# A change to a kernel

A Trainium2 kernel in raw Bass. Each change is traced through the code before it is run; then its result is given, and at the end why.

## The inputs

From the reference program:

~~~python
kernel_name = 'mk_gnn_resnorm_d4_gnn_r8_f2c5f4'
~~~

The reference program's inputs, by name, type and shape:

~~~text
x: float32 [12500, 64]
src: int32 [200000]
dst: int32 [200000]
edge_attr_64: float32 [200000, 64]
edge_type_8: int32 [200000]
edge_weight: float32 [200000]
L0_gnn_W_self: float32 [64, 64]
L0_gnn_W_neigh: float32 [64, 64]
L0_gnn_bias: float32 [64]
L1_gnn_W1: float32 [64, 64]
L1_gnn_b1: float32 [64]
L1_gnn_W2: float32 [64, 64]
L1_gnn_b2: float32 [64]
L2_gnn_W: float32 [64, 128]
L2_gnn_b: float32 [64]
L2_gnn_gamma: float32 [64]
L2_gnn_beta: float32 [64]
L3_gnn_W_self: float32 [64, 64]
L3_gnn_b_self: float32 [64]
L3_gnn_W: float32 [8, 64, 64]
L3_gnn_att_src: float32 [8, 64]
L3_gnn_att_dst: float32 [8, 64]
L3_gnn_bias: float32 [8, 64]
~~~

## The kernel

This version passes the check below. Parts that the changes do not touch are left out, as marked.

~~~python
import concourse.bass as bass
from concourse import mybir
from contextlib import ExitStack
N, E, D, R = 12500, 200000, 64, 8
P, S = 125, 8
GE = P * S
G = E // GE
Q = 4
IT = G // Q
W = 128
NW = -(-N // W)
NP = NW * W
FW = 32
BT = 7
NB = NW // BT
BC = BT * W
HB = BC // 2
TAIL = N - (NB - 1) * BC
TAIL_TILES, TAIL_ROWS = TAIL // W, TAIL % W
HROW = 72
T = E // P
SG = 100
BIG = 1e37
EPS_LN = 1e-5
WEIGHTS = [("ws65", (65, 64)), ("wn", (64, 64)), ("w1", (64, 64)), ("b1", (64, 1)), ("w2b", (65, 64)),
# ... lines 26 to 28 left out
def program(nc, x, src_p, dst_p, type_p, weight_p, dst_f, type_f, edge_attr, weights, out):
    f32, i32, i16, bf16 = mybir.dt.float32, mybir.dt.int32, mybir.dt.int16, mybir.dt.bfloat16
    ALU, ACT, AX = mybir.AluOpType, mybir.ActivationFunctionType, mybir.AxisListType
    dram = lambda n, s, d=f32: nc.dram_tensor(n, s, d, kind="Internal").ap()
# ... lines 33 to 40 left out
    with ExitStack() as ctx:
        sb = lambda n, s, d=f32: ctx.enter_context(nc.sbuf_tensor(n, s, d))
        ps = lambda n, s: ctx.enter_context(nc.psum_tensor(n, s, f32))
        sem = lambda n: ctx.enter_context(nc.semaphore(n))
        ident, iota = sb("ident", [128, 128]), sb("iota", [128, W])
        fine_col, node_col = sb("fine_col", [128, NP // FW]), sb("node_col", [128, NW])
        rel_col = sb("rel_col", [128, R])
        wt = {n: sb("w_" + n, list(s)) for n, s in WEIGHTS}
        wn66, wj66 = sb("wn66", [D + 2, D + 2]), sb("wj66", [D + 2, D])
        wd65, wself65 = sb("wd65", [65, D]), sb("wself65", [65, D])
        sdw, brow = sb("sdw", [D, 2 * R]), sb("brow", [1, D])
# ... lines 52 to 58 left out
        trip, trip_s = sb("trip", [128, G, S, 3]), sb("trip_s", [128, T, 3])
# ... lines 60 to 70 left out
        xs, xd = sb("xs", [128, 2, BT, D]), sb("xd", [128, 2, BT, D + 1])
        stage, xt = sb("stage", [128, 2, BC]), sb("xt", [65, 2, BC])
        ya, yb, yo = sb("ya", [128, BT, D]), sb("yb", [128, BT, D]), sb("yo", [128, 2, BT, D])
# ... lines 74 to 80 left out
        src_i, type_i, dst_i = [trip_flat.bitcast(i32)[:, k * T:(k + 1) * T] for k in range(3)]
        dstn_i = scan_flat.bitcast(i32)[:, 0:T]
        dst16 = scan_flat[:, 2 * T:2 * T + T // 2].bitcast(i16)
        stat_i = oh[0:SG, :, :, :].rearrange("p a s w -> p (a s w)")[:, 0:2 * GE].bitcast(i32)
        stat_i = stat_i.rearrange("p (a e) -> p a e", a=2)
        self_h = [flat[:, 0:BT * R * D].rearrange("p (t r d) -> p t r d", t=BT, r=R)
                  for flat in (trip[:, :, :, :].rearrange("p g s c -> p (g s c)"),
                               trip_s[:, :, :].rearrange("p t c -> p (t c)"))]
        hst = sum_t[:, 0:2 * BT * R * HROW].rearrange("p (u t r c) -> p u t r c", u=2, t=BT, r=R)
        rtype, brk_f, brk_b, lead, trail, val, fwd = [sum_t[0:P, k * T:(k + 1) * T] for k in range(7)]
        bwd, best, off = [trip_flat[:, k * T:(k + 1) * T] for k in range(3)]
        scan_dst_i, scan_type_i = fwd.bitcast(i32), rtype.bitcast(i32)
        run_row = gat[0:1, :, :, :].rearrange("a q s c -> a (q s c)")[:, 0:P * (2 * R + 2)]\
# ... lines 94 to 98 left out
        p_sum, p_tr = ps("p_sum", [128, 2, 512]), ps("p_tr", [128, 2, 512])
        p_a, p_b = ps("p_a", [128, 2, 512]), ps("p_b", [128, 2, 512])
        p_tr_flat = p_tr[:, :, :].rearrange("p a c -> p (a c)")
# ... lines 102 to 123 left out
        NS = 6
        s_tail = sem("s_tail")
        s_xs = [sem(f"s_xs{u}") for u in range(2)]
        s_xfree = [sem(f"s_xfree{n}") for n in range(NS)]
        s_tr = {n: sem(f"s_tr{n}") for n in (0, 1, 2, 4, 5)}
        s_stage = {n: sem(f"s_stage{n}") for n in (0, 1, 2, 4, 5)}
        s_mid = {n: sem(f"s_mid{n}") for n in (1, 2, 3, 5)}
        s_act = {n: sem(f"s_act{n}") for n in (1, 2, 3, 4)}
        s_mm = [sem(f"s_mm{n}") for n in range(NS)]
        s_sqrt_in, s_sqrt = [{n: sem(f"s_{k}{n}") for n in (0, 1, 3, 5)} for k in ("sqrt_in", "sqrt")]
        s_y = {n: sem(f"s_y{n}") for n in (0, 1, 3, 4, 5)}
        s_yst = [sem(f"s_yst{u}") for u in range(2)]
        s_yfree = {n: sem(f"s_yfree{n}") for n in (0, 1, 3, 4, 5)}
        s_table = sem("s_table")
        s_bn, s_bnr, s_bnc = sem("s_bn"), sem("s_bnr"), sem("s_bnc")
        s_h = [[sem(f"s_h{n}_{k}") for k in range(2)] for n in range(2)]
        s_hc = [[sem(f"s_hc{n}_{k}") for k in range(2)] for n in range(2)]
# ... lines 141 to 147 left out
            def __init__(self, eng, s):
                self.eng, self.s, self.n = eng, s, 0
            def start(self):
                self.eng.sem_clear(self.s)
                self.n = 0
            def add(self, ins):
                ins.then_inc(self.s, 1)
                self.n += 1
            def wait(self):
                self.eng.wait_ge(self.s, self.n)
            def __call__(self, ins):
                self.add(ins)
                self.wait()
        def wait_reg(eng, s, v):
            eng.wait_ge(s, v)
            eng.sem_inc(s_turn, 1)
        def group_windows(eng, table, g):
            v = eng.value_load(win[0:1, table, bass.ds(g, 1)], min_val=0, max_val=(NW * G << 16) - 1)
            return eng.snap((v >> 7) & 511), eng.snap((v & 127) + 1), eng.snap(v >> 16)
        def within(v, most):
            return nc.s_assert_within(v, 0, most, skip_runtime_bounds_check_because=(
                "a group's last window holds its largest dst, which is below N"))
        def two_step(eng, first, second):
            def snap(v):
                return v if isinstance(v, int) else eng.snap(v)
            first(0, 0, 0)
            with eng.Fori(0, NI - 1) as it:
                first(it, 1, snap(it * 2 + 1))
                second(it, 0, snap(it * 2))
                first(snap(it + 1), 0, snap(it * 2 + 2))
                second(it, 1, snap(it * 2 + 1))
            first(NI - 1, 1, NB - 1)
            for u in range(2):
                second(NI - 1, u, NB - 2 + u)
        def rows(table, b):
            return table[bass.ds(b * BC, BC), :].rearrange("(t p) d -> p t d", p=W)
        def of_group(buf, g):
            return buf[:, bass.ds(g, 1), :].rearrange("p a s -> p (a s)")
        def bc(ap, *shape):
            return ap.to_broadcast(list(shape))
        def by_tile(ap, width):
            return bc(ap.unsqueeze(2), P, S, width)
        def nodes(b, width=BC, at=0):
            return bass.ds(b * BC + at, width)
        X = [x, x1_d, x2_d, x2_d, x3_d, x3_d]
        Y = {0: x1_d, 1: x2_d, 3: x3_d, 5: out}
        NI = NB // 2
        stored = {0: 0, 1: 1, 3: 2, 4: 3, 5: 4}
        @block.sync
        def _(sp):
            flat = "p g s -> p (g s)"
            sp.dma_start(stat_i, dst_f.rearrange("(a g e) -> g a e", a=2, g=SG)).then_inc(s_load[0], 16)
            sp.dma_start(dst_i, dst_p.rearrange(flat)).then_inc(s_load[1], 16)
            sp.dma_start(edge_w[:, 0:G, :].rearrange(flat), weight_p.rearrange(flat)).then_inc(s_load[2], 16)
            for q in range(Q):
                sp.dma_start(idx[:, q, :], src_p[:, q, :]).then_inc(s_idx[q], 16)
            sp.dma_start(src_i, src_p.rearrange(flat)).then_inc(s_load[3], 16)
            sp.dma_start(type_i, type_p.rearrange(flat)).then_inc(s_load[4], 16)
            sp.dma_start(dstn_i, dst_f.rearrange("(p t) -> p t", p=P)).then_inc(s_load[5], 16)
            for name, _ in WEIGHTS:
                sp.dma_start(wt[name][:, :], weights[name]).then_inc(s_wload, 16)
            sp.wait_ge(s_prep, 1)
            sp.dma_start(wn66[0:D, 0:D], weights["wn"]).then_inc(s_patch, 16)
            sp.dma_start(wself65[D:D + 1, :], brow[0:1, :]).then_inc(s_patch, 16)
            sp.dma_start(wself65[0:D, :], weights["wself"]).then_inc(s_patch, 16)
            sp.dma_start(wd65[D:D + 1, :], weights["b2"]).then_inc(s_patch, 16)
            sp.wait_ge(s_key, 1)
            sp.dma_start(key_d.rearrange(flat), src_i).then_inc(s_keyst, 16)
            sp.dma_start(dst16_d.rearrange("(p t) -> p t", p=P), dst16).then_inc(s_keyst, 16)
            def refill(n, q, it, source):
                wait_reg(sp, s_free[q], it + (2 + IT * n))
                sp.dma_start(idx[:, q, :], source[:, bass.ds(it * Q + (Q + q), 1), :]
                             .rearrange("p a s -> p (a s)")).then_inc(s_idx[q], 16)
            def first_indices(n, source):
                for q in range(Q):
                    sp.wait_ge(s_free[q], IT * n + 1)
                    sp.dma_start(idx[:, q, :], source[:, q, :]).then_inc(s_idx[q], 16)
            def dense_io(n):
                r0 = (NB - 1) * BC
                def load(u, b):
                    sp.dma_start(xs[:, u, :, :], rows(X[n], b)).then_inc(s_xs[u], 16)
                def load_last():
                    if X[n] is not x:
                        return load(1, NB - 1)
                    sp.dma_start(xs[0:TAIL_ROWS, 1, TAIL_TILES, :], x[r0 + TAIL_TILES * W:N, :])\
                        .then_inc(s_tail, 16)
                    sp.wait_ge(s_tail, 16)
                    sp.dma_start(xs[:, 1, 0:TAIL_TILES, :], x[r0:r0 + TAIL_TILES * W, :]
                                 .rearrange("(t p) d -> p t d", p=W)).then_inc(s_xs[1], 16)
                def store(u, it, b):
                    if n in Y:
                        sp.dma_start(rows(Y[n], b), yo[:, u, :, :]).then_inc(s_yst[u], 16)
                    elif n == 4:
                        sp.dma_start(rel_d[bass.ds(b * BC * R, BC * R), :]
                                     .rearrange("(t p r) c -> p t (r c)", p=W, r=R),
                                     hst[:, u, :, :, :].rearrange("p t r c -> p t (r c)")).then_inc(s_yst[u], 16)
                def store_last():
                    if Y.get(n) is not out:
                        return store(1, NI - 1, NB - 1)
                    sp.dma_start(out[r0:r0 + TAIL_TILES * W, :].rearrange("(t p) d -> p t d", p=W),
                                 yo[:, 1, 0:TAIL_TILES, :]).then_inc(s_yst[1], 16)
                    sp.dma_start(out[r0 + TAIL_TILES * W:N, :], yo[0:TAIL_ROWS, 1, TAIL_TILES, :])\
                        .then_inc(s_tail, 16)
                def turn(it, final):
                    for u in range(2):
                        b = it * 2 + u
                        if n != 2:
                            wait_reg(sp, s_y[n], b + 1)
                            if n == 4:
                                wait_reg(sp, s_act[n], b + 1)
                            store(u, it, b)
                        wait_reg(sp, s_xfree[n], b + 3)
                        if final and u == 1:
                            load_last()
                        else:
                            load(u, b + 2)
                        if n != 2:
                            wait_reg(sp, s_yst[u], it * 16 + 16 * (1 + NI * stored[n]))
                            sp.sem_inc(s_yfree[n], 1)
                if n:
                    sp.wait_ge(s_xfree[n - 1], NB + 2)
                for u in range(2):
                    load(u, u)
                with sp.Fori(0, NI - 2) as it:
# ... lines 272 to 275 left out
                for b in (NB - 2, NB - 1):
                    sp.wait_ge(s_y[n], b + 1)
                    if n == 4:
                        sp.wait_ge(s_act[n], b + 1)
                    if b == NB - 2:
                        store(0, NI - 1, b)
                    else:
                        store_last()
                for u in range(2):
                    sp.wait_ge(s_yst[u], 16 * NI * (1 + stored[n]))
                if n == 5:
                    sp.wait_ge(s_tail, 32)
# ... lines 288 to 312 left out
            def dst_row(u, g):
                sp.dma_start(drow[:, u, :], dst16_d[bass.ds(g * GE, GE)].unsqueeze(0).to_broadcast([128, GE]))\
                    .then_inc(s_drow[u], 16)
# ... lines 316 to 319 left out
            def pass3(it, final):
                for q in range(Q):
                    if not (final and q >= Q - 2):
                        wait_reg(sp, s_drused, it * Q + (q + 1))
                        dst_row(q % 2, it * Q + (q + 2))
                    if not final:
                        refill(3, q, it, key_d)
# ... lines 327 to 330 left out
            sp.dma_start(trip_d.rearrange("(g p e) -> p g e", g=G, p=P),
                         trip[0:P, :, :, :].rearrange("p g s c -> p g (s c)")).then_inc(s_tripd, 16)
            sp.wait_ge(s_tripd, 16)
            sp.dma_start(scan_flat, trip_d.rearrange("(p e) -> p e", p=P)).then_inc(s_scan, 16)
# ... lines 335 to 359 left out
        def _(pool):
            nc.gpsimd.memset(ident[:, :], 0.0).then_inc(s_const, 1)
            pool.wait_ge(s_const, 1)
            exact = dict(allow_small_or_imprecise_dtypes=True)
            nc.gpsimd.affine_select(out=ident[:, :], in_=ident[:, :], compare_op=ALU.not_equal, fill=1.0, base=0,
                                    pattern=[[-1, 128]], channel_multiplier=1).then_inc(s_const, 1)
            nc.gpsimd.iota(iota[:, :], pattern=[[1, W]], base=0, channel_multiplier=0, **exact).then_inc(s_const, 1)
            nc.gpsimd.iota(fine_col[:, :], pattern=[[FW, NP // FW]], base=0, channel_multiplier=0, **exact)\
                .then_inc(s_const, 1)
            nc.gpsimd.iota(node_col[:, :], pattern=[[W, NW]], base=0, channel_multiplier=1, **exact)\
                .then_inc(s_const, 1)
            nc.gpsimd.iota(rel_col[:, :], pattern=[[1, R]], base=0, channel_multiplier=0, **exact).then_inc(s_const, 1)
            def gather_pass(n, table, width):
                with pool.Fori(0, IT) as it:
                    for q in range(Q):
                        wait_reg(pool, s_idx[q], it * 16 + 16 * (1 + IT * n))
                        wait_reg(pool, s_free[q], it + (1 + IT * n))
                        for s in range(S):
                            nc.gpsimd.indirect_dma_start(
                                out=gat[:, q, s, 0:width], out_offset=None, in_=table,
                                in_offset=bass.IndirectOffsetOnAxis(ap=idx[:, q, s:s + 1], axis=0),
                            ).then_inc(s_gat[q], 16)
            gather_pass(0, x, D)
            for n, table in ((1, x1_d), (2, x2_d)):
                pool.wait_ge(s_table, n)
                gather_pass(n, table, D)
            pool.wait_ge(s_table, 4)
            pool.wait_ge(s_keyst, 32)
            gather_pass(3, rel_d, HROW)
            pool.wait_ge(s_alphal, 16)
            with pool.Fori(0, IT) as it:
                for q in range(Q):
                    g = it * Q + q
                    alpha = of_group(edge_w, g)
                    wait_reg(pool, s_group, it * Q + (q + 1))
                    wait_reg(pool, s_held[q], it * 16 + 16)
                    nc.gpsimd.tensor_tensor(msg[:, q % 2, :, 0:D], gat[:, q, :, 0:D], by_tile(alpha, D), ALU.mult)
                    wait_reg(pool, s_oh[4][0], it * Q + (q + 1))
                    nc.gpsimd.tensor_tensor(msg[:, q % 2, :, D:HROW], toh[:, q % 2, :, :], by_tile(alpha, R), ALU.mult)\
                        .then_inc(s_msg, 1)
                    wait_reg(pool, s_msg, it * Q + (2 * G + q + 1))
                    pool.sem_inc(s_free[q], 1)
            with pool.Fori(0, NI) as it:
                for u in range(2):
                    wait_reg(pool, s_self, it * 2 + (u + 1))
                    width = R * D // 2
                    v = self_h[u].rearrange("p t r d -> p t (r d)")
                    for step in range(3):
                        nc.gpsimd.tensor_tensor(v[:, :, 0:width], v[:, :, 0:width], v[:, :, width:2 * width], ALU.add)\
                            .then_inc(s_pch, 1)
                        wait_reg(pool, s_pch, it * 6 + (u * 3 + step + 1))
                        width //= 2
                    pool.sem_inc(s_selfsum, 1)
        @block.scalar
        def _(act):
            def square_root(n, b, k, per):
                wait_reg(act, s_sqrt_in[n], b * per + (k + 1))
                if k == per - 1:
                    nc.scalar.activation(r2[:, :], r2[:, :], ACT.Sqrt, bias=eps_col[:, 0:1], scale=1.0 / D)\
                        .then_inc(s_sqrt[n], 1)
                else:
                    nc.scalar.activation(r1[:, :], r1[:, :], ACT.Sqrt).then_inc(s_sqrt[n], 1)
            act.wait_ge(s_vconst, 2)
            act.wait_ge(s_sum[0], 1)
            def stage_in(n, width):
                def copies(it, u, b):
                    wait_reg(act, s_mm[n], b + 1)
                    nc.scalar.activation(stage[0:width, u, :], sum_t[0:width, nodes(b)], ACT.Copy)
                    wait_reg(act, s_tr[n], b + 1)
                    nc.scalar.activation(xt[0:D, u, :], p_tr_flat[0:D, 0:BC], ACT.Copy).then_inc(s_stage[n], 1)
                return copies
            def roots(n, per):
                def take(it, u, b):
                    for k in range(per):
                        square_root(n, b, k, per)
                return take
# ... lines 436 to 442 left out
            def hidden(it, u, b):
                wait_reg(act, s_mid[1], b + 1)
                for h, bank in ((0, p_a), (1, p_b)):
                    ins = nc.scalar.activation(xt[0:D, u, h * HB:(h + 1) * HB], bank[0:D, u, 0:HB], ACT.Relu,
                                               bias=wt["b1"][:, 0:1])
                ins.then_inc(s_act[1], 1)
            two_step(act, hidden, roots(1, 1))
            with act.Fori(0, NI) as it:
                for u in range(2):
                    b = act.snap(it * 2 + u)
                    wait_reg(act, s_mm[2], b + 1)
                    wait_reg(act, s_tr[2], b + 3)
                    nc.scalar.activation(stage[0:D + 1, u, :], p_tr_flat[0:D + 1, 0:BC], ACT.Copy)\
                        .then_inc(s_stage[2], 1)
            act.wait_ge(s_bn, 1)
            nc.scalar.activation(bnm[:, 2:3], bnm[:, 1:2], ACT.Sqrt, bias=eps_col[0:D, 0:1]).then_inc(s_bnr, 1)
            act.wait_ge(s_bnc, 1)
            def scale_shift(it, u, b):
                wait_reg(act, s_mid[3], b + 1)
                nc.scalar.activation(stage[0:D, u, :], sum_t[0:D, nodes(b)], ACT.Identity,
                                     bias=bnm[:, 4:5], scale=bnm[:, 3:4]).then_inc(s_act[3], 1)
            two_step(act, scale_shift, roots(3, 1))
            act.wait_ge(s_zero, 1)
            with act.Fori(0, NI) as it:
                for u in range(2):
                    b = act.snap(it * 2 + u)
                    wait_reg(act, s_mm[4], b + 1)
                    wait_reg(act, s_tr[4], b + 1)
                    nc.scalar.activation(xt[0:D, u, :], p_tr_flat[0:D, 0:BC], ACT.Copy).then_inc(s_stage[4], 1)
                    wait_reg(act, s_yfree[4], b + 1)
                    for t in range(u, BT, 2):
                        m = (BT * u + t) // 2
                        wait_reg(act, s_h[0][0], it * BT + (m + 1))
                        nc.scalar.activation(hst[:, u, t, :, 0:D],
                                             p_a[:, 0, :].rearrange("p (r d) -> p r d", r=R), ACT.Copy)\
                            .then_inc(s_hc[0][0], 1)
                    wait_reg(act, s_hc[0][0], it * BT + (m + 2))
                    act.sem_inc(s_act[4], 1)
            act.wait_ge(s_zero, 2)
            def free_slot(q, it):
                wait_reg(act, s_scan_copy, it * Q + (q + 1))
                wait_reg(act, s_hest[q], it * 16 + 16)
                act.sem_inc(s_free[q], 1)
            with act.Fori(0, IT) as it:
                for q in range(Q):
# ... lines 488 to 490 left out
                    nc.scalar.activation(trip[0:P, bass.ds(it * Q + q, 1), :, 0].rearrange("p a s -> p (a s)"),
                                         gat[:, q, :, D], ACT.Copy).then_inc(s_scan_copy, 1)
                    if q:
                        free_slot(q - 1, it)
# ... lines 495 to 503 left out
        def _(pe):
# ... lines 505 to 519 left out
            def sum_pass(n, width, ready, lhs):
                with pe.Fori(0, IT) as it:
                    for q in range(Q):
                        _, cnt, cum = group_windows(pe, 0, it * Q + q)
                        ready(it, q)
                        with pe.Fori(0, cnt) as k:
                            for s in range(S):
                                if s % (S // 2) == 0:
                                    pe.wait_ge(s_oh[n][s // (S // 2)], cum + k + 1)
                                ins = nc.tensor.matmul(p_sum[0:width, 0, 0:W], lhs(q, s), oh[:, 0, s, :],
                                                       start=(s == 0), stop=(s == S - 1))
                            ins.then_inc(s_agg[n], 1)
            def transposes(n, width, src):
                for t in range(BT):
                    ins = nc.tensor.transpose(p_tr[0:width, t // 4, (t % 4) * W:(t % 4 + 1) * W], src(t), ident[:, :])
                ins.then_inc(s_tr[n], 1)
            def tile(buf, u, t, k):
                return buf[0:k, u, t * W:(t + 1) * W]
            sum_pass(0, D + 2, lambda it, q: wait_reg(pe, s_msg, it * Q + (q + 1)), lambda q, s: msg[:, q % 2, s, 0:D + 2])
            with pe.Fori(0, NI) as it:
                for u in range(2):
                    b = pe.snap(it * 2 + u)
                    wait_reg(pe, s_xs[u], it * 16 + 16 * (1 + NI * 0))
                    wait_reg(pe, s_stage[0], b + 1)
                    transposes(0, D, lambda t: xs[:, u, t, :])
                    wait_reg(pe, s_stage[0], b + 2)
                    wait_reg(pe, s_xfree[0], b + 1)
                    for t in range(BT):
                        nc.tensor.matmul(p_a[:, u, t * D:(t + 1) * D], tile(xt, u, t, D + 1), wt["ws65"][:, :],
                                         start=True, stop=True)
                        ins = nc.tensor.matmul(p_b[:, u, t * 66:(t + 1) * 66], tile(stage, u, t, 66), wn66[:, :],
                                               start=True, stop=True)
                    ins.then_inc(s_mm[0], 1)
            sum_pass(1, D, lambda it, q: wait_reg(pe, s_msg, it * Q + (G + q + 1)), lambda q, s: msg[:, q % 2, s, 0:D])
            def layer1(it, u, b):
                wait_reg(pe, s_xs[u], it * 16 + 16 * (1 + NI * 1))
                wait_reg(pe, s_stage[1], b + 1)
                transposes(1, D, lambda t: xs[:, u, t, :])
                wait_reg(pe, s_stage[1], b + 2)
                wait_reg(pe, s_xfree[1], b + 1)
                for h, bank in ((0, p_a), (1, p_b)):
                    ins = nc.tensor.matmul(bank[0:D, u, 0:HB], wt["w1"][:, :],
                                           stage[0:D, u, h * HB:(h + 1) * HB], start=True, stop=True)
                ins.then_inc(s_mid[1], 1)
            def layer2(it, u, b):
                wait_reg(pe, s_act[1], b + 1)
                for t in range(BT):
                    ins = nc.tensor.matmul(p_a[:, u, t * D:(t + 1) * D], tile(xt, u, t, D + 1),
                                           wt["w2b"][:, :], start=True, stop=True)
                ins.then_inc(s_mm[1], 1)
            two_step(pe, layer1, layer2)
            sum_pass(2, D, lambda it, q: wait_reg(pe, s_gat[q], it * 128 + 128 * (1 + 2 * IT)),
                     lambda q, s: gat[:, q, s, 0:D])
            pe.wait_ge(s_sum[2], 1)
            with pe.Fori(0, NI) as it:
                for u in range(2):
                    b = pe.snap(it * 2 + u)
                    wait_reg(pe, s_act[2], b + 1)
                    wait_reg(pe, s_stage[2], b + 1)
                    transposes(2, D + 1, lambda t: xd[:, u, t, :])
                    wait_reg(pe, s_stage[2], b + 2)
                    wait_reg(pe, s_mid[2], b + 1)
                    for h, bank in ((0, p_a), (1, p_b)):
                        nc.tensor.matmul(bank[0:D, u, 0:HB], wd65[:, :], stage[0:D + 1, u, h * HB:(h + 1) * HB],
                                         start=True, stop=False)
                        ins = nc.tensor.matmul(bank[0:D, u, 0:HB], wj66[:, :], sum_t[0:D + 2, nodes(b, HB, h * HB)],
                                               start=False, stop=True)
                    ins.then_inc(s_mm[2], 1)
            with pe.Fori(0, NI) as it:
                for u in range(2):
                    b = pe.snap(it * 2 + u)
                    wait_reg(pe, s_mid[3], b + 3)
                    wait_reg(pe, s_xfree[3], b + 1)
                    for t in range(BT):
                        ins = nc.tensor.transpose(p_b[:, u, t * D:(t + 1) * D], tile(xt, u, t, D), ident[0:D, 0:D])
                    ins.then_inc(s_mm[3], 1)
            with pe.Fori(0, NI) as it:
                for u in range(2):
                    b = pe.snap(it * 2 + u)
                    wait_reg(pe, s_xs[u], it * 16 + 16 * (1 + NI * 4))
                    wait_reg(pe, s_stage[4], b + 1)
                    transposes(4, D, lambda t: xs[:, u, t, :])
                    wait_reg(pe, s_stage[4], b + 2)
                    wait_reg(pe, s_xfree[4], b + 1)
                    for t in range(BT):
                        nc.tensor.matmul(p_sum[:, u, t * 16:(t + 1) * 16], tile(xt, u, t, D), sdw[:, :],
                                         start=True, stop=True)
                    for t in range(BT):
                        k, m = (BT * u + t) % 2, (BT * u + t) // 2
                        wait_reg(pe, s_hc[0][k], it * BT + (m + 1))
                        ins = nc.tensor.matmul(p_a[:, k, :], tile(xt, u, t, D), wt["wcat"][:, :],
                                               start=True, stop=True)
                        ins.then_inc(s_h[0][k], 1)
                    wait_reg(pe, s_h[0][k], it * BT + (m + 1))
                    pe.sem_inc(s_mm[4], 1)
            with pe.Fori(0, IT) as it:
                for q in range(Q):
                    first, cnt, cum = group_windows(pe, 1, it * Q + q)
                    with pe.Fori(0, cnt) as k:
                        wait_reg(pe, s_oh[3][0], cum + k + 1)
                        w = within(first + k, NW - 1)
# ... lines 621 to 625 left out
            with pe.Fori(0, IT) as it:
                for q in range(Q):
                    u = q % 2
                    def window(ready):
                        for s in range(S):
                            if s % (S // 2) == 0:
                                ready(s // (S // 2))
                            ins = nc.tensor.matmul(p_sum[0:HROW, u, 0:W], msg[:, u, s, :], oh[:, u, s, :],
                                                   start=(s == 0), stop=(s == S - 1))
                        ins.then_inc(s_agg[4], 1)
                    _, cnt, cum = group_windows(pe, 0, it * Q + q)
                    wait_reg(pe, s_msg, it * Q + (2 * G + q + 1))
                    window(lambda h: wait_reg(pe, s_oh[4][h], it * Q + (q + 1)))
                    with pe.If(cnt > 1):
                        with pe.Fori(1, cnt) as k:
                            window(lambda h: None if h else wait_reg(pe, s_more, cum + k + 1))
            with pe.Fori(0, NI) as it:
                for u in range(2):
                    b = pe.snap(it * 2 + u)
                    wait_reg(pe, s_xs[u], it * 16 + 16 * (1 + NI * 5))
                    wait_reg(pe, s_stage[5], b + 1)
                    transposes(5, D, lambda t: xs[:, u, t, :])
                    wait_reg(pe, s_stage[5], b + 2)
                    wait_reg(pe, s_xfree[5], b + 1)
                    for t in range(BT):
                        nc.tensor.matmul(p_a[:, u, t * D:(t + 1) * D], tile(xt, u, t, D + 1), wself65[:, :],
                                         start=True, stop=True)
                        ins = nc.tensor.matmul(p_b[:, u, t * HROW:(t + 1) * HROW], tile(stage, u, t, HROW),
                                               ident[0:HROW, 0:HROW], start=True, stop=True)
                    ins.then_inc(s_mid[5], 1)
                    for t in range(BT):
                        k, m = (BT * u + t) % 2, (BT * u + t) // 2
                        wait_reg(pe, s_hc[1][k], it * BT + (m + 1))
                        ins = nc.tensor.matmul(p_sum[:, k, :], tile(xt, u, t, D), wt["wcat"][:, :],
                                               start=True, stop=True)
                        ins.then_inc(s_h[1][k], 1)
                    wait_reg(pe, s_h[1][k], it * BT + (m + 1))
                    pe.sem_inc(s_mm[5], 1)
        @block.vector
        def _(dve):
            ch = Chain(dve, s_vch)
            vec = nc.vector
            for q in range(Q):
                dve.sem_inc(s_free[q], 1)
# ... lines 670 to 680 left out
            vec.memset(msg[:, :, :, D + 1], 1.0).then_inc(s_vconst, 1)
            vec.memset(xs[:, :, :, :], 0.0).then_inc(s_vconst, 1)
            ch.start()
            dve.wait_ge(s_load[0], 16)
# ... lines 685 to 738 left out
            def sum_windows(n, width, g, first, cnt, cum):
                with dve.Fori(0, cnt) as k:
# ... lines 741 to 749 left out
                    part = sum_t[0:width, bass.ds(at * FW, W)]
                    vec.tensor_tensor(part, part, p_sum[0:width, 0, 0:W], ALU.add).then_inc(s_acc, 1)
            def piped_pass(width):
                half = S // 2
                def one_hot(u, g, at, h, dones):
                    dst = dstf[:, bass.ds(g, 1), h * half:(h + 1) * half].rearrange("p a s -> p (a s)")
                    ins = vec.scalar_tensor_tensor(
                        out=oh[:, u, h * half:(h + 1) * half, :], in0=bc(dst.unsqueeze(2), P, half, W),
                        scalar=fine_col[0:P, bass.ds(at, 1)], in1=bc(iota[0:P, :].unsqueeze(1), P, half, W),
                        op0=ALU.subtract, op1=ALU.is_equal)
                    if dones[h] is not None:
                        ins.then_inc(dones[h], 1)
                def add(u, at, done):
                    wait_reg(dve, s_agg[4], done)
                    part = sum_t[0:width, bass.ds(at * FW, W)]
                    vec.tensor_tensor(part, part, p_sum[0:width, u, 0:W], ALU.add).then_inc(s_acc, 1)
                def first_window(u, g):
                    at = within(group_windows(dve, 0, g)[0], (N - 1) // FW)
                    vec.tensor_tensor(toh[:, u, :, :], by_tile(of_group(typef, g), R),
                                      bc(rel_col[0:P, :].unsqueeze(1), P, S, R), ALU.is_equal)
                    for h in range(2):
                        one_hot(u, g, at, h, s_oh[4])
# ... lines 772 to 792 left out
            def sum_pass(n, width, prepare, done=None):
                ch.start()
                ch(vec.memset(sum_t[0:max(width, D + 2), :], 0.0))
                with dve.Fori(0, IT) as it:
                    for q in range(Q):
                        g = it * Q + q
                        first, cnt, cum = group_windows(dve, 0, g)
                        prepare(it, q, g)
                        sum_windows(n, width, g, first, cnt, cum)
                        if done:
                            done(q)
                vec.memset(r1[:, :], 0.0).then_inc(s_sum[n], 1)
            def weighted(it, q, g):
                wait_reg(dve, s_gat[q], it * 16 * S + 16 * S)
                w = of_group(edge_w, g)
                vec.tensor_copy(msg[:, q % 2, :, D], w)
                vec.tensor_tensor(msg[:, q % 2, :, 0:D], gat[:, q, :, 0:D], by_tile(w, D), ALU.mult)\
                    .then_inc(s_msg, 1)
                wait_reg(dve, s_msg, it * Q + (q + 1))
                dve.sem_inc(s_free[q], 1)
            def layer_norm(n, b, u):
                ch(vec.tensor_reduce(out=r2[:, :], in_=ya[:, :, :], op=ALU.add, axis=AX.X))
                ch(vec.tensor_scalar(r2[:, :], r2[:, :], 1.0 / D, None, ALU.mult))
                ch(vec.tensor_tensor(ya[:, :, :], ya[:, :, :], bc(r2[:, :].unsqueeze(2), 128, BT, D), ALU.subtract))
                ch(vec.tensor_tensor(yb[:, :, :], ya[:, :, :], ya[:, :, :], ALU.mult))
                ch(vec.tensor_reduce(out=r2[:, :], in_=yb[:, :, :], op=ALU.add, axis=AX.X))
                dve.sem_inc(s_sqrt_in[n], 1)
                wait_reg(dve, s_sqrt[n], b * (2 if n == 0 else 1) + (2 if n == 0 else 1))
                ch(vec.reciprocal(r2[:, :], r2[:, :]))
                wait_reg(dve, s_yfree[n], b + 1)
                vec.tensor_tensor(yo[:, u, :, :], ya[:, :, :], bc(r2[:, :].unsqueeze(2), 128, BT, D), ALU.mult)\
                    .then_inc(s_y[n], 1)
                wait_reg(dve, s_y[n], b + 1)
            def bank(p, u, width):
                return p[:, u, 0:BT * width].rearrange("p (t d) -> p t d", t=BT)
# ... lines 828 to 851 left out
            def prepare1(it, q, g):
                wait_reg(dve, s_gat[q], it * 128 + 128 * (1 + IT))
                wait_reg(dve, s_ea[q], it * 16 + 16)
                vec.tensor_tensor(ea[:, q, :, :], ea[:, q, :, :], gat[:, q, :, 0:D], ALU.add).then_inc(s_pre, 1)
            sum_pass(1, D, prepare1)
            def add_sums(it, u, b):
                wait_reg(dve, s_tr[1], b + 1)
                vec.tensor_tensor(stage[0:D, u, :], p_tr_flat[0:D, 0:BC], sum_t[0:D, nodes(b)], ALU.add)\
                    .then_inc(s_stage[1], 1)
            def finish(n, p):
                def residual(it, u, b):
                    ch.start()
                    wait_reg(dve, s_mm[n], b + 3)
                    wait_reg(dve, s_xs[u], it * 16 + 16 * (1 + NI * n))
                    ch(vec.tensor_tensor(ya[:, :, :], bank(p, u, D), xs[:, u, :, :], ALU.add))
                    dve.sem_inc(s_xfree[n], 1)
                    layer_norm(n, b, u)
                return residual
            two_step(dve, add_sums, finish(1, p_a))
            def prepare2(it, q, g):
                pass
            sum_pass(2, D, prepare2, lambda q: dve.sem_inc(s_free[q], 1))
            def scale_rows(it, u, b):
                wait_reg(dve, s_xs[u], it * 16 + 16 * (1 + NI * 2))
                wait_reg(dve, s_tr[2], b + 1)
                dv = deg[:, bass.ds(b * BT, BT)]
                vec.tensor_copy(xd[:, u, :, D], dv)
                vec.tensor_tensor(xd[:, u, :, 0:D], xs[:, u, :, :], bc(dv.unsqueeze(2), 128, BT, D), ALU.mult)\
                    .then_inc(s_act[2], 1)
                wait_reg(dve, s_act[2], b + 1)
                dve.sem_inc(s_xfree[2], 1)
            def keep_h(it, u, b):
                wait_reg(dve, s_mm[2], b + 3)
                vec.tensor_copy(sum_t[0:D, nodes(b, HB)], p_a[0:D, u, 0:HB])
                vec.tensor_copy(sum_t[0:D, nodes(b, HB, HB)], p_b[0:D, u, 0:HB]).then_inc(s_mid[2], 1)
# ... lines 887 to 900 left out
            def leaky(it, u, b):
                wait_reg(dve, s_act[3], b + 1)
                vec.scalar_tensor_tensor(out=xt[0:D, u, :], in0=stage[0:D, u, :], scalar=0.01,
                                         in1=stage[0:D, u, :], op0=ALU.mult, op1=ALU.max).then_inc(s_mid[3], 1)
# ... lines 905 to 910 left out
            with dve.Fori(0, NI) as it:
                for u in range(2):
# ... lines 913 to 927 left out
                    ch(vec.scalar_tensor_tensor(out=table[:, :, R:2 * R], in0=sd[:, :, 0:R], scalar=0.2,
                                                in1=sd[:, :, 0:R], op0=ALU.mult, op1=ALU.max))
                    wait_reg(dve, s_hc[0][1], it * BT + (m + 2))
                    dve.sem_inc(s_y[4], 1)
            ch.start()
# ... lines 933 to 1078 left out
            dve.sem_inc(s_alpha, 1)
            dve.wait_ge(s_alphal, 16)
            piped_pass(HROW)
            def scale_self(it, u, b):
                ch.start()
                wait_reg(dve, s_mid[5], b + 1)
                nb = bank(p_b, u, HROW)
                ch(vec.tensor_scalar(self_w[:, :, :], nb[:, :, D:HROW], -1.0, 1.0, ALU.mult, ALU.add))
                for t in range(BT):
                    k, m = (BT * u + t) % 2, (BT * u + t) // 2
                    wait_reg(dve, s_h[1][k], it * BT + (m + 1))
                    vec.tensor_tensor(self_h[u][:, t, :, :], p_sum[:, k, :].rearrange("p (r d) -> p r d", r=R),
                                      bc(self_w[:, t, :].unsqueeze(2), 128, R, D), ALU.mult)\
                        .then_inc(s_hc[1][k], 1)
                for k in range(2):
                    m = (BT * u + BT - 1 - (BT * u + BT - 1 + k) % 2) // 2
                    wait_reg(dve, s_hc[1][k], it * BT + (m + 2))
                dve.sem_inc(s_self, 1)
            def finish5(it, u, b):
                ch.start()
                own, nb = bank(p_a, u, D), bank(p_b, u, HROW)
                wait_reg(dve, s_xs[u], it * 16 + 16 * (1 + NI * 5))
                ch(vec.tensor_tensor(ya[:, :, :], xs[:, u, :, :], own, ALU.add))
                ch(vec.tensor_tensor(ya[:, :, :], ya[:, :, :], nb[:, :, 0:D], ALU.add))
                dve.sem_inc(s_xfree[5], 1)
                wait_reg(dve, s_selfsum, b + 1)
                ch(vec.tensor_tensor(ya[:, :, :], ya[:, :, :], self_h[u][:, :, 0, :], ALU.add))
                layer_norm(5, b, u)
            two_step(dve, scale_self, finish5)
def kernel(**inputs):
    import numpy as np
    import concourse.bacc as bacc
    from concourse.bass_utils import run_bass_kernel_spmd
    nc = bacc.Bacc("TRN2", target_bir_lowering=False, num_devices=1)
    arrays = {}
    def given(name, a):
        a = np.ascontiguousarray(a)
        arrays[f"in_{name}"] = a
        return nc.dram_tensor(f"in_{name}", a.shape, mybir.dt.from_np(a.dtype), kind="ExternalInput").ap()
    i = {k: np.asarray(v) for k, v in inputs.items()}
    grouped = lambda a: a.reshape(G, P, S).transpose(1, 0, 2)
    w2 = i["L2_gnn_W"].T
    laid = {
        "ws65": np.concatenate([i["L0_gnn_W_self"].T, i["L0_gnn_bias"][None]]), "wn": i["L0_gnn_W_neigh"].T,
        "w1": i["L1_gnn_W1"], "b1": i["L1_gnn_b1"][:, None],
        "w2b": np.concatenate([i["L1_gnn_W2"], i["L1_gnn_b2"][None]]),
        "wi": w2[:D], "wj": w2[D:], "b2": i["L2_gnn_b"][None],
        "gamma": i["L2_gnn_gamma"][:, None], "beta": i["L2_gnn_beta"][:, None],
        "wself": i["L3_gnn_W_self"], "bself": i["L3_gnn_b_self"][None],
        "wcat": i["L3_gnn_W"].transpose(1, 0, 2).reshape(D, R * D),
        "wrt": i["L3_gnn_W"].transpose(2, 0, 1).reshape(D, R * D),
        "att": np.stack([i["L3_gnn_att_src"], i["L3_gnn_att_dst"]], -1).transpose(1, 0, 2).reshape(D, 2 * R),
        "rbias": i["L3_gnn_bias"].reshape(1, R * D),
    }
    args = [given("x", i["x"]), given("src_p", grouped(i["src"])), given("dst_p", grouped(i["dst"])),
            given("type_p", grouped(i["edge_type_8"])), given("weight_p", grouped(i["edge_weight"])),
            given("dst_f", i["dst"]), given("type_f", i["edge_type_8"]), given("edge_attr", i["edge_attr_64"]),
            {name: given(name, laid[name]) for name, _ in WEIGHTS}]
    out = nc.dram_tensor("out", (N, D), mybir.dt.float32, kind="ExternalOutput").ap()
    program(nc, *args, out)
    return run_bass_kernel_spmd(nc, [arrays], core_ids=[0]).results[0]["out"]
~~~

## The check

Each version is built for the chip and then run in the instruction-level simulator with its race detector on. The run must end, and the outputs must be finite and agree with the reference within bounds. A version can fail by a data race, a semaphore race, a deadlock, NaN or inf, wrong values, a read of memory that it has not written, or a refusal by the build. The simulator fills memory that was never written with NaN and refuses most reads of bytes that still belong to an earlier tile.

## Change 1, to the kernel above

~~~diff
--- before.py
+++ after.py
@@ -251,17 +251,16 @@
                 def turn(it, final):
                     for u in range(2):
                         b = it * 2 + u
-                        if n != 2:
-                            wait_reg(sp, s_y[n], b + 1)
-                            if n == 4:
-                                wait_reg(sp, s_act[n], b + 1)
-                            store(u, it, b)
                         wait_reg(sp, s_xfree[n], b + 3)
                         if final and u == 1:
                             load_last()
                         else:
                             load(u, b + 2)
                         if n != 2:
+                            wait_reg(sp, s_y[n], b + 1)
+                            if n == 4:
+                                wait_reg(sp, s_act[n], b + 1)
+                            store(u, it, b)
                             wait_reg(sp, s_yst[u], it * 16 + 16 * (1 + NI * stored[n]))
                             sp.sem_inc(s_yfree[n], 1)
                 if n:
@@ -463,21 +462,21 @@
                                      bias=bnm[:, 4:5], scale=bnm[:, 3:4]).then_inc(s_act[3], 1)
             two_step(act, scale_shift, roots(3, 1))
             act.wait_ge(s_zero, 1)
-            with act.Fori(0, NI) as it:
-                for u in range(2):
-                    b = act.snap(it * 2 + u)
-                    wait_reg(act, s_mm[4], b + 1)
-                    wait_reg(act, s_tr[4], b + 1)
-                    nc.scalar.activation(xt[0:D, u, :], p_tr_flat[0:D, 0:BC], ACT.Copy).then_inc(s_stage[4], 1)
-                    wait_reg(act, s_yfree[4], b + 1)
-                    for t in range(u, BT, 2):
-                        m = (BT * u + t) // 2
-                        wait_reg(act, s_h[0][0], it * BT + (m + 1))
-                        nc.scalar.activation(hst[:, u, t, :, 0:D],
-                                             p_a[:, 0, :].rearrange("p (r d) -> p r d", r=R), ACT.Copy)\
-                            .then_inc(s_hc[0][0], 1)
-                    wait_reg(act, s_hc[0][0], it * BT + (m + 2))
-                    act.sem_inc(s_act[4], 1)
+            def turned(it, u, b):
+                wait_reg(act, s_mm[4], b + 1)
+                wait_reg(act, s_tr[4], b + 1)
+                nc.scalar.activation(xt[0:D, u, :], p_tr_flat[0:D, 0:BC], ACT.Copy).then_inc(s_stage[4], 1)
+            def even_tiles(it, u, b):
+                wait_reg(act, s_yfree[4], b + 1)
+                for t in range(u, BT, 2):
+                    m = (BT * u + t) // 2
+                    wait_reg(act, s_h[0][0], it * BT + (m + 1))
+                    nc.scalar.activation(hst[:, u, t, :, 0:D],
+                                         p_a[:, 0, :].rearrange("p (r d) -> p r d", r=R), ACT.Copy)\
+                        .then_inc(s_hc[0][0], 1)
+                wait_reg(act, s_hc[0][0], it * BT + (m + 2))
+                act.sem_inc(s_act[4], 1)
+            two_step(act, turned, even_tiles)
             act.wait_ge(s_zero, 2)
             def free_slot(q, it):
                 wait_reg(act, s_scan_copy, it * Q + (q + 1))
@@ -536,20 +535,22 @@
             def tile(buf, u, t, k):
                 return buf[0:k, u, t * W:(t + 1) * W]
             sum_pass(0, D + 2, lambda it, q: wait_reg(pe, s_msg, it * Q + (q + 1)), lambda q, s: msg[:, q % 2, s, 0:D + 2])
-            with pe.Fori(0, NI) as it:
-                for u in range(2):
-                    b = pe.snap(it * 2 + u)
-                    wait_reg(pe, s_xs[u], it * 16 + 16 * (1 + NI * 0))
-                    wait_reg(pe, s_stage[0], b + 1)
-                    transposes(0, D, lambda t: xs[:, u, t, :])
-                    wait_reg(pe, s_stage[0], b + 2)
-                    wait_reg(pe, s_xfree[0], b + 1)
-                    for t in range(BT):
-                        nc.tensor.matmul(p_a[:, u, t * D:(t + 1) * D], tile(xt, u, t, D + 1), wt["ws65"][:, :],
-                                         start=True, stop=True)
-                        ins = nc.tensor.matmul(p_b[:, u, t * 66:(t + 1) * 66], tile(stage, u, t, 66), wn66[:, :],
-                                               start=True, stop=True)
-                    ins.then_inc(s_mm[0], 1)
+            def turn_rows(n):
+                def take(it, u, b):
+                    wait_reg(pe, s_xs[u], it * 16 + 16 * (1 + NI * n))
+                    wait_reg(pe, s_stage[n], b + 1)
+                    transposes(n, D, lambda t: xs[:, u, t, :])
+                return take
+            def products0(it, u, b):
+                wait_reg(pe, s_stage[0], b + 2)
+                wait_reg(pe, s_xfree[0], b + 1)
+                for t in range(BT):
+                    nc.tensor.matmul(p_a[:, u, t * D:(t + 1) * D], tile(xt, u, t, D + 1), wt["ws65"][:, :],
+                                     start=True, stop=True)
+                    ins = nc.tensor.matmul(p_b[:, u, t * 66:(t + 1) * 66], tile(stage, u, t, 66), wn66[:, :],
+                                           start=True, stop=True)
+                ins.then_inc(s_mm[0], 1)
+            two_step(pe, turn_rows(0), products0)
             sum_pass(1, D, lambda it, q: wait_reg(pe, s_msg, it * Q + (G + q + 1)), lambda q, s: msg[:, q % 2, s, 0:D])
             def layer1(it, u, b):
                 wait_reg(pe, s_xs[u], it * 16 + 16 * (1 + NI * 1))
@@ -593,25 +594,21 @@
                     for t in range(BT):
                         ins = nc.tensor.transpose(p_b[:, u, t * D:(t + 1) * D], tile(xt, u, t, D), ident[0:D, 0:D])
                     ins.then_inc(s_mm[3], 1)
-            with pe.Fori(0, NI) as it:
-                for u in range(2):
-                    b = pe.snap(it * 2 + u)
-                    wait_reg(pe, s_xs[u], it * 16 + 16 * (1 + NI * 4))
-                    wait_reg(pe, s_stage[4], b + 1)
-                    transposes(4, D, lambda t: xs[:, u, t, :])
-                    wait_reg(pe, s_stage[4], b + 2)
-                    wait_reg(pe, s_xfree[4], b + 1)
-                    for t in range(BT):
-                        nc.tensor.matmul(p_sum[:, u, t * 16:(t + 1) * 16], tile(xt, u, t, D), sdw[:, :],
-                                         start=True, stop=True)
-                    for t in range(BT):
-                        k, m = (BT * u + t) % 2, (BT * u + t) // 2
-                        wait_reg(pe, s_hc[0][k], it * BT + (m + 1))
-                        ins = nc.tensor.matmul(p_a[:, k, :], tile(xt, u, t, D), wt["wcat"][:, :],
-                                               start=True, stop=True)
-                        ins.then_inc(s_h[0][k], 1)
-                    wait_reg(pe, s_h[0][k], it * BT + (m + 1))
-                    pe.sem_inc(s_mm[4], 1)
+            def products4(it, u, b):
+                wait_reg(pe, s_stage[4], b + 2)
+                wait_reg(pe, s_xfree[4], b + 1)
+                for t in range(BT):
+                    nc.tensor.matmul(p_sum[:, u, t * 16:(t + 1) * 16], tile(xt, u, t, D), sdw[:, :],
+                                     start=True, stop=True)
+                for t in range(BT):
+                    k, m = (BT * u + t) % 2, (BT * u + t) // 2
+                    wait_reg(pe, s_hc[0][k], it * BT + (m + 1))
+                    ins = nc.tensor.matmul(p_a[:, k, :], tile(xt, u, t, D), wt["wcat"][:, :],
+                                           start=True, stop=True)
+                    ins.then_inc(s_h[0][k], 1)
+                wait_reg(pe, s_h[0][k], it * BT + (m + 1))
+                pe.sem_inc(s_mm[4], 1)
+            two_step(pe, turn_rows(4), products4)
             with pe.Fori(0, IT) as it:
                 for q in range(Q):
                     first, cnt, cum = group_windows(pe, 1, it * Q + q)
@@ -639,28 +636,24 @@
                     with pe.If(cnt > 1):
                         with pe.Fori(1, cnt) as k:
                             window(lambda h: None if h else wait_reg(pe, s_more, cum + k + 1))
-            with pe.Fori(0, NI) as it:
-                for u in range(2):
-                    b = pe.snap(it * 2 + u)
-                    wait_reg(pe, s_xs[u], it * 16 + 16 * (1 + NI * 5))
-                    wait_reg(pe, s_stage[5], b + 1)
-                    transposes(5, D, lambda t: xs[:, u, t, :])
-                    wait_reg(pe, s_stage[5], b + 2)
-                    wait_reg(pe, s_xfree[5], b + 1)
-                    for t in range(BT):
-                        nc.tensor.matmul(p_a[:, u, t * D:(t + 1) * D], tile(xt, u, t, D + 1), wself65[:, :],
-                                         start=True, stop=True)
-                        ins = nc.tensor.matmul(p_b[:, u, t * HROW:(t + 1) * HROW], tile(stage, u, t, HROW),
-                                               ident[0:HROW, 0:HROW], start=True, stop=True)
-                    ins.then_inc(s_mid[5], 1)
-                    for t in range(BT):
-                        k, m = (BT * u + t) % 2, (BT * u + t) // 2
-                        wait_reg(pe, s_hc[1][k], it * BT + (m + 1))
-                        ins = nc.tensor.matmul(p_sum[:, k, :], tile(xt, u, t, D), wt["wcat"][:, :],
-                                               start=True, stop=True)
-                        ins.then_inc(s_h[1][k], 1)
-                    wait_reg(pe, s_h[1][k], it * BT + (m + 1))
-                    pe.sem_inc(s_mm[5], 1)
+            def products5(it, u, b):
+                wait_reg(pe, s_stage[5], b + 2)
+                wait_reg(pe, s_xfree[5], b + 1)
+                for t in range(BT):
+                    nc.tensor.matmul(p_a[:, u, t * D:(t + 1) * D], tile(xt, u, t, D + 1), wself65[:, :],
+                                     start=True, stop=True)
+                    ins = nc.tensor.matmul(p_b[:, u, t * HROW:(t + 1) * HROW], tile(stage, u, t, HROW),
+                                           ident[0:HROW, 0:HROW], start=True, stop=True)
+                ins.then_inc(s_mid[5], 1)
+                for t in range(BT):
+                    k, m = (BT * u + t) % 2, (BT * u + t) // 2
+                    wait_reg(pe, s_hc[1][k], it * BT + (m + 1))
+                    ins = nc.tensor.matmul(p_sum[:, k, :], tile(xt, u, t, D), wt["wcat"][:, :],
+                                           start=True, stop=True)
+                    ins.then_inc(s_h[1][k], 1)
+                wait_reg(pe, s_h[1][k], it * BT + (m + 1))
+                pe.sem_inc(s_mm[5], 1)
+            two_step(pe, turn_rows(5), products5)
         @block.vector
         def _(dve):
             ch = Chain(dve, s_vch)
~~~

### Trace

1. Hunks in order.
 - SP `turn`: for each u, the wait on `s_xfree[n]` and the load into `xs[:, u]` now precede the waits on `s_y[n]`/`s_act[4]` and the store of `yo`/`hst`. `s_yst` and `s_yfree` follow as before.
 - ACT layer 4: the plain loop is split into `turned` (`p_tr` to `xt`, `s_stage[4]`) and `even_tiles` (`p_a[:, 0]` to `hst`, `s_hc[0][0]`, `s_act[4]`), run by `two_step`.
 - PE layer 0: `turn_rows(0)` (`xs` to `p_tr`, `s_tr[0]`) and `products0` (`p_a`, `p_b`, `s_mm[0]`), run by `two_step`.
 - PE layer 4: `turn_rows(4)` and `products4` (`p_sum`, `p_a`, `s_h[0]`, `s_mm[4]`).
 - PE layer 5: `turn_rows(5)` and `products5` (`p_a`, `p_b`, `s_mid[5]`, `p_sum`, `s_h[1]`, `s_mm[5]`).
 No tensor, shape or semaphore is added.

2. What `two_step` issues. `first(0,0,0)`; then for it=0: `first(0,1,1)`, `second(0,0,0)`, `first(1,0,2)`, `second(0,1,1)`; and so on. With T for transposes and P for products, PE issues T0, T1, P0, T2, P1, T3, P2, ... With NW=98, BT=7, NB=14 and NI=7, the last trip (it=5) issues T11, P10, T12, P11, then T13, P12, P13. The old order was T0, P0, T1, P1, T2. So T(b+1) now stands ahead of P(b).

3. Starting values. `finish` reads block b's product after `s_mm[n] >= b + 3`, and P(b) adds one, so `s_mm` starts at 2. SP ends a layer on `s_xfree[n - 1] >= NB + 2` with one increment per block, so `s_xfree` starts at 2. P(b) waits for `s_stage[n] >= b + 2` after copy b, so `s_stage` starts at 1. The lines that set these are left out, but the waits fix them. `s_mid[5]` is awaited at `b + 1` by the reader of block b, so it starts at 0.

4. SP hunk. Could the earlier load overwrite `xs[:, u]` while block b is still read? The load of b+2 waits for `s_xfree[n] >= b + 3`. In layers 1, 3 and 5 that increment follows the chained DVE add that reads `xs`, and PE's transposes of block b come before the products which that add needs. Their matmuls complete in program order, as the Trainium skill's tensor-engine page states. The wait sits directly in front of the load, so this closes. Could the move starve the store? `dve.sem_inc(s_xfree[n], 1)` precedes `layer_norm` on DVE, so the release does not wait on block b's store. For layers 0 and 4 the release line is left out.

5. PE layer 0. Does T1 overwrite `p_tr` while ACT copies block 0? T1 waits for `s_stage[0] >= 2`, which is copy 0 finished. P0 waits for the same value. Copy 1 into `xt[:, 1]` needs `s_mm[0] >= 2`, the starting value; copy 2 into slot 0 needs 3, which is P0, ahead of T2. T2 needs load 2, hence the release of block 0. The DVE loop of this layer is left out; on the printed lines the order holds as it does for `layer1`/`layer2`. No fault is found here.

6. PE and ACT layer 4 together. ACT issues turned0, turned1, even0, turned2, even1. P0 waits for `s_hc[0][0]`, which even0 feeds. even0 stands behind turned1, which needs `s_tr[4] >= 2`, that is T1; T1 is ahead of P0 on PE and needs only turned0. turned1's wait `s_mm[4] >= 2` is met at the start. Then turned2 needs `s_mm[4] >= 3` (P0) and T2, both behind what even0 feeds. T2 needs load 2, which waits on `s_xfree[4] >= 3`, incremented in a DVE loop still taken one block at a time. Block 0 there depends on P0, already issued. even2 needs `s_yfree[4] >= 3`, which SP posts after store 0; that store needs `s_act[4] >= 1` from even0. No cycle shows in the printed lines.

7. PE layer 5 against DVE. DVE still runs `two_step(dve, scale_self, finish5)`: S0, S1, F0, S2, F1, ... Does F0 depend on anything that PE now issues late?
 - S1 is `scale_self(0, 1, 1)`. It begins with `wait_reg(dve, s_mid[5], b + 1)`, so it needs `s_mid[5] >= 2`.
 - The only printed increment of `s_mid[5]` is `ins.then_inc(s_mid[5], 1)` in `products5`, one per block. The value 2 needs P1.
 - F0 stands after S1 in DVE's program. F0 holds `dve.sem_inc(s_xfree[5], 1)`, which takes `s_xfree[5]` from 2 to 3.

8. What P1 needs. PE issues T2 before P1. T2 is `turn_rows(5)` with it=1, u=0, b=2; its first line waits for `s_xs[0] >= 1*16 + 16*(1 + 7*5)` = 592.
 - Each layer loads 7 blocks into each slot: one at the start, then one for each of the pair's 6 turns. Five layers leave `s_xs[0]` at 16*35 = 560. Layer 5's first load makes it 576.
 - 592 needs `load(0, 2)`, issued in `turn(0, ...)` with u=0 after `wait_reg(sp, s_xfree[5], b + 3)`, that is 3.
 - So T2 needs load 2, load 2 needs F0, F0 stands behind S1, S1 needs P1, and P1 stands behind T2 on PE. The chain closes on itself.

9. Does anything break that chain? SP's new order helps nothing: its first wait of that turn is the very `s_xfree[5] >= 3`. Suppose the start value of `s_xfree[5]` were 3: then load 2 could be issued while slot 0 was still to be read, and `s_xfree[n - 1] >= NB + 2` for the other layers shows 2 as the scheme. Suppose `s_mid[5]` began above 0: S0 with `s_mid[5] >= 1` would then read `p_b` before P0, so 0 stands. PE's wait sits in its own instruction stream, so P1 cannot be issued past it; the partial reordering that the Trainium skill's tensor-engine page gives concerns weight loads, and matmuls stay in program order.
 In the old order P1 followed T1 with only `s_xfree[5] >= 2` to wait for, so S1 and F0 could run before T2 needed its load.

10. Why layer 1 does not share this. There DVE's first step, `add_sums`, waits for `s_tr[1]` (transposes), not for products. Layer 5 is different because its first DVE step consumes a product.

11. Does an earlier fault pre-empt this? Steps 4 to 6 find none in the printed lines. No bank is newly shared: `p_tr` stays guarded by `s_stage`, and `p_a`/`p_b` by `s_xfree` and `s_hc`. No operand changes engine or memory, so on that count the build has nothing new to refuse.

12. Forecast. The fault of steps 7 and 8 holds on every schedule: in layer 5, PE stops at T2, DVE at S1 and SP at `s_xfree[5] >= 3`, each waiting on another. The run is expected to stop without ending.

Verdict before the run: it deadlocks (chance of passing: 3 in 100).

### Result

The version deadlocked.

~~~text
DeadlockException: Deadlock detected!
simulate(): machine quiescent with 5 timeline(s) still parked — deadlock:
  Core 0: SP waits for DVE, DVE waits for PE, PE waits for SP.
  The program has branches, so an instruction said to be still to come may never run.
  Core 0: SP is stuck at I-876 (EventSemaphore, just before kernel.py:228): s_xfree5 (Sem189) is 2 and must be >= 3. DVE I-7045 (EventSemaphore, just before kernel.py:1098) would add 1, but comes 29 instructions after I-6993, where DVE is stuck; 3 more instructions would add to it.
  Core 0: DVE is stuck at I-6993 (EventSemaphore, just before kernel.py:1079): s_mid5 (Sem203) is 1 and must be >= 2. PE I-3908 (Matmult, kernel.py:645) adds 1 on each pass of its loop, and PE is stuck in that loop at I-3950; 3 more instructions would add to it.
  Core 0: PE is stuck at I-3950 (EventSemaphore, just before kernel.py:533): s_xs0 (Sem182) is 576 and must be >= 592. SP I-885 (DMACopy, kernel.py:228) would add 16, but comes 2 instructions after I-876, where SP is stuck; 1 more instruction would add to it.
  Core 0: ACT is stuck at I-2139 (EventSemaphore, just before kernel.py:417): s_sqrt_in5 (Sem217) is 0 and must be >= 1. DVE I-7062 (EventSemaphore, just before kernel.py:814) would add 1, but comes 38 instructions after I-6993, where DVE is stuck; 3 more instructions would add to it.
  ... the rest is left out
~~~

## Trying a fix

Steps 7 and 8 found this cycle. SP's `s_xfree5` of 2, needing 3, DVE's `s_mid5` of 1, needing 2, and PE's `s_xs0` of 576, needing 592, are load 2, S1 and T2. Finishing block 0 before S1 frees load 2 and keeps PE's new order.

~~~diff
--- before.py
+++ after.py
@@ -1098,5 +1098,9 @@
                 ch(vec.tensor_tensor(ya[:, :, :], ya[:, :, :], self_h[u][:, :, 0, :], ALU.add))
                 layer_norm(5, b, u)
-            two_step(dve, scale_self, finish5)
+            with dve.Fori(0, NI) as it:
+                for u in range(2):
+                    b = dve.snap(it * 2 + u)
+                    scale_self(it, u, b)
+                    finish5(it, u, b)
 def kernel(**inputs):
     import numpy as np
~~~

DVE now issues S0, F0, S1, F1. F0 needs only P0, already ahead of T2, and its `s_xfree[5]` increment frees load 2, so T2 and then P1 can issue. F0 also waits for Pool's sum and ACT's root of block 0. ACT's layer 5 loop is left out; copies one block ahead of the roots fit this order, since copy 1 needs only T1. Buffers keep their guards, and layers 0 and 4 already ran past the change. Chance of passing: 90 in 100.

The patched version passed the check.

The patched version ran to the end and its outputs passed, though it was not run on a chip. The patch cures the fault but adds more order than needed: only F0's `dve.sem_inc(s_xfree[5], 1)` had to precede S1, yet all of F0 now does. DVE in layer 5 gives up its lookahead over Pool's sum. The try's "F0 needs only P0" holds only for PE's work: F0 also waits for its load, for `s_yfree[5]` and, as the try adds, for Pool and ACT. Its "copy 1 needs only T1" leaves out the wait of `stage_in` for `s_mm[n]`, which is met at the start if `s_mm[5]` starts at 2 as step 3 infers. What the try says of ACT's order in layer 5 rests on left-out lines.

## Why change 1 failed

The deciding rule comes from the code: each engine's program stops at its wait, so an increment behind a wait cannot help to meet it. Before the change, the plain PE loop put P1 ahead of T2, so S1 and F0 could run before PE asked for load 2. A chip would hang too (not run); the Trainium skill's debugging page lists unsatisfiable semaphore waits as a cause of hangs.

The trace in hindsight. Steps 7 and 8 decided it. Step 9 is false in "P1 followed T1 with only `s_xfree[5] >= 2` to wait for": P1 also waits for `s_stage[5] >= 3`. Step 6 is false in "needs only turned0": T1 also waits for `s_xs[1]`. Step 4 is false for layer 3 in "PE's transposes of block b come before the products which that add needs": there PE issues no products, only transposes of `xt` into `p_b`, and does not read `xs`. None of these touches the finding. The failing run bears out the start values of `s_xfree[5]` and `s_mid[5]` that steps 3 and 9 give; it does not print `s_mm` or `s_stage`. Steps 5 and 6 leaned on left-out DVE lines; that run got past layers 0 and 4, so no deadlock lay there, and the patched version passed with their hunks in place.

To carry over. When one engine's loop is pipelined so that the next block's input step precedes this block's product, check whether the consumer engine, also pipelined, releases that input's buffer only after waiting for a later product, one that the first engine issues behind the input step which needs that buffer refilled.
